# A change to a kernel

A Trainium2 kernel in Tile. Each change is traced through the code before it is run; then its result is given, and at the end why.

## The reference

~~~python
import numpy as np
import jax
import jax.numpy as jnp
def _softmax(x, axis=-1):
    return jax.nn.softmax(x, axis=axis)
def _gelu(x):
    return jax.nn.gelu(x, approximate=True)
def _silu(x):
    return jax.nn.silu(x)
def _sigmoid(x):
    return jax.nn.sigmoid(x)
def _layernorm(x, axis=-1, eps=1e-5):
    m = jnp.mean(x, axis=axis, keepdims=True)
    v = jnp.var(x, axis=axis, keepdims=True)
    return (x - m) / jnp.sqrt(v + eps)
def _scatter_add(tgt, idx, src, axis=0):
    return tgt.at[idx].add(src)
def _segment_sum(src, seg, n):
    return jax.ops.segment_sum(src, seg, n)
kernel_name = 'mk_conv_seq_d2_conv_nchw512_64207e'
def setup_inputs(seed: int = 0):
    np.random.seed(seed)
    _w = jnp.asarray
    def _rec_inputs():
        import jax
        import jax.numpy as jnp
        _gk = jax.random.key(seed)
        x = -0.0002928 + 1 * jax.random.normal(jax.random.fold_in(_gk, 1), (8, 512, 32, 32), jnp.float32)
        return x
    x = _rec_inputs()
    def _L0_conv_setup():
        import jax, jax.numpy as jnp
        import numpy as np
        GROUPS = 8
        N_HEADS = 8
        EPS = 1e-05
        key = jax.random.key(seed)
        ks = jax.random.split(key, 3)
        B, C, H, W = (8, 512, 32, 32)
        x = jax.random.normal(ks[0], (B, C, H, W), dtype=jnp.float32)
        qkv_w = jax.random.normal(ks[1], (3 * C, C), dtype=jnp.float32) * (1.0 / np.sqrt(C))
        proj_w = jax.random.normal(ks[2], (C, C), dtype=jnp.float32) * (1.0 / np.sqrt(C))
        return {'x': x, 'norm_gamma': jnp.ones((C,), jnp.float32), 'norm_beta': jnp.zeros((C,), jnp.float32), 'qkv_w': qkv_w, 'qkv_b': jnp.zeros((3 * C,), jnp.float32), 'proj_w': proj_w, 'proj_b': jnp.zeros((C,), jnp.float32)}
    _L0_conv_all = _L0_conv_setup()
    _L0_conv_in = {k: v for k, v in _L0_conv_all.items() if k in ('norm_gamma', 'norm_beta', 'qkv_w', 'qkv_b', 'proj_w', 'proj_b', )}
    del _L0_conv_all
    def _L1_conv_setup():
        import jax, jax.numpy as jnp
        import numpy as np
        EPS = 1e-05
        GROUPS = 8
        NUM_HEADS = 8
        def _group_norm(x, w, b):
            B, C, H, W = x.shape
            xg = x.reshape(B, GROUPS, -1)
            mean = xg.mean(axis=-1, keepdims=True)
            var = xg.var(axis=-1, keepdims=True)
            xn = ((xg - mean) * jax.lax.rsqrt(var + EPS)).reshape(B, C, H, W)
            return xn * w[None, :, None, None] + b[None, :, None, None]
        key = jax.random.key(seed)
        ks = jax.random.split(key, 6)
        C = 512
        s = 1.0 / np.sqrt(C)
        return {'x': jax.random.normal(ks[0], (8, C, 32, 32), dtype=jnp.float32), 'gn_w': jnp.ones((C,), jnp.float32), 'gn_b': jnp.zeros((C,), jnp.float32), 'wq': jax.random.normal(ks[1], (C, C), jnp.float32) * s, 'bq': jnp.zeros((C,), jnp.float32), 'wk': jax.random.normal(ks[2], (C, C), jnp.float32) * s, 'bk': jnp.zeros((C,), jnp.float32), 'wv': jax.random.normal(ks[3], (C, C), jnp.float32) * s, 'bv': jnp.zeros((C,), jnp.float32), 'wp': jax.random.normal(ks[4], (C, C), jnp.float32) * s, 'bp': jnp.zeros((C,), jnp.float32)}
    _L1_conv_all = _L1_conv_setup()
    _L1_conv_in = {k: v for k, v in _L1_conv_all.items() if k in ('gn_w', 'gn_b', 'wq', 'bq', 'wk', 'bk', 'wv', 'bv', 'wp', 'bp', )}
    del _L1_conv_all
    return {
        "x": x,
        "L0_conv_norm_gamma": _L0_conv_in["norm_gamma"],
        "L0_conv_norm_beta": _L0_conv_in["norm_beta"],
        "L0_conv_qkv_w": _L0_conv_in["qkv_w"],
        "L0_conv_qkv_b": _L0_conv_in["qkv_b"],
        "L0_conv_proj_w": _L0_conv_in["proj_w"],
        "L0_conv_proj_b": _L0_conv_in["proj_b"],
        "L1_conv_gn_w": _L1_conv_in["gn_w"],
        "L1_conv_gn_b": _L1_conv_in["gn_b"],
        "L1_conv_wq": _L1_conv_in["wq"],
        "L1_conv_bq": _L1_conv_in["bq"],
        "L1_conv_wk": _L1_conv_in["wk"],
        "L1_conv_bk": _L1_conv_in["bk"],
        "L1_conv_wv": _L1_conv_in["wv"],
        "L1_conv_bv": _L1_conv_in["bv"],
        "L1_conv_wp": _L1_conv_in["wp"],
        "L1_conv_bp": _L1_conv_in["bp"],
    }
def reference(x, L0_conv_norm_gamma, L0_conv_norm_beta, L0_conv_qkv_w, L0_conv_qkv_b, L0_conv_proj_w, L0_conv_proj_b, L1_conv_gn_w, L1_conv_gn_b, L1_conv_wq, L1_conv_bq, L1_conv_wk, L1_conv_bk, L1_conv_wv, L1_conv_bv, L1_conv_wp, L1_conv_bp):
    import jax
    import jax.numpy as jnp
    def _L0_conv_ref(x, norm_gamma, norm_beta, qkv_w, qkv_b, proj_w, proj_b):
        import jax, jax.numpy as jnp
        import numpy as np
        GROUPS = 8
        N_HEADS = 8
        EPS = 1e-05
        B, C, H, W = x.shape
        nh = N_HEADS
        hd = C // nh
        scale = hd ** (-0.5)
        S = H * W
        xg = x.reshape(B, GROUPS, -1)
        mean = xg.mean(axis=-1, keepdims=True)
        var = xg.var(axis=-1, keepdims=True)
        xn = ((xg - mean) * jax.lax.rsqrt(var + EPS)).reshape(B, C, H, W)
        xn = xn * norm_gamma[None, :, None, None] + norm_beta[None, :, None, None]
        qkv = jnp.einsum('oc,bchw->bohw', qkv_w, xn) + qkv_b[None, :, None, None]
        qkv = qkv.reshape(B, 3, nh, hd, S)
        q, k, v = (qkv[:, 0], qkv[:, 1], qkv[:, 2])
        attn = jax.nn.softmax(jnp.einsum('bhds,bhdt->bhst', q, k) * scale, axis=-1)
        out = jnp.einsum('bhst,bhdt->bhds', attn, v).reshape(B, C, H, W)
        return x + jnp.einsum('oc,bchw->bohw', proj_w, out) + proj_b[None, :, None, None]
    def _L1_conv_ref(x, gn_w, gn_b, wq, bq, wk, bk, wv, bv, wp, bp):
        import jax, jax.numpy as jnp
        import numpy as np
        EPS = 1e-05
        GROUPS = 8
        NUM_HEADS = 8
        def _group_norm(x, w, b):
            B, C, H, W = x.shape
            xg = x.reshape(B, GROUPS, -1)
            mean = xg.mean(axis=-1, keepdims=True)
            var = xg.var(axis=-1, keepdims=True)
            xn = ((xg - mean) * jax.lax.rsqrt(var + EPS)).reshape(B, C, H, W)
            return xn * w[None, :, None, None] + b[None, :, None, None]
        B, C, H, W = x.shape
        n_heads = NUM_HEADS
        d = C // n_heads
        scale = 1.0 / np.sqrt(d)
        x_flat = x.reshape(B, C, H * W).transpose(0, 2, 1)
        xn = _group_norm(x, gn_w, gn_b).reshape(B, C, H * W).transpose(0, 2, 1)
        q = (xn @ wq.T + bq).reshape(B, H * W, n_heads, d)
        k = (xn @ wk.T + bk).reshape(B, H * W, n_heads, d)
        v = (xn @ wv.T + bv).reshape(B, H * W, n_heads, d)
        attn = jnp.einsum('bnhd,bmhd->bhnm', q, k) * scale
        attn = jax.nn.softmax(attn, axis=-1)
        out = jnp.einsum('bhnm,bmhd->bnhd', attn, v).reshape(B, H * W, C)
        out = out @ wp.T + bp
        out = out + x_flat
        return out.transpose(0, 2, 1).reshape(B, C, H, W)
    def _gn(v, G=32, eps=1e-5):
        B_, C_, H_, W_ = v.shape
        g = v.reshape(B_, G, C_ // G, H_, W_)
        m = jnp.mean(g, axis=(2, 3, 4), keepdims=True)
        s = jnp.var(g, axis=(2, 3, 4), keepdims=True)
        return ((g - m) / jnp.sqrt(s + eps)).reshape(v.shape)
    def _ln_c(v, eps=1e-6):
        m = jnp.mean(v, axis=1, keepdims=True)
        s = jnp.var(v, axis=1, keepdims=True)
        return (v - m) / jnp.sqrt(s + eps)
    def _ln_t(v, eps=1e-5):
        m = jnp.mean(v, axis=-1, keepdims=True)
        s = jnp.var(v, axis=-1, keepdims=True)
        return (v - m) / jnp.sqrt(s + eps)
    def _to_tokens(v):
        B_, C_, H_, W_ = v.shape
        return v.reshape(B_, C_, H_ * W_).transpose(0, 2, 1)
    def _from_tokens(t, like):
        B_, C_, H_, W_ = like.shape
        return t.transpose(0, 2, 1).reshape(B_, C_, H_, W_)
    x = _L0_conv_ref(x, L0_conv_norm_gamma, L0_conv_norm_beta, L0_conv_qkv_w, L0_conv_qkv_b, L0_conv_proj_w, L0_conv_proj_b)
    x = _L1_conv_ref(x, L1_conv_gn_w, L1_conv_gn_b, L1_conv_wq, L1_conv_bq, L1_conv_wk, L1_conv_bk, L1_conv_wv, L1_conv_bv, L1_conv_wp, L1_conv_bp)
    return x
~~~

## The kernel

This version passes the check below. Parts that the changes do not touch are left out, as marked.

~~~python
from collections import deque
from contextlib import ExitStack
import concourse.bass as bass
import concourse.tile as tile
from concourse import mybir
from concourse._compat import with_exitstack
from concourse.masks import make_identity
F32 = mybir.dt.float32
BF16 = mybir.dt.bfloat16
I32 = mybir.dt.int32
AF = mybir.ActivationFunctionType
ALU = mybir.AluOpType
# ... lines 13 to 15 left out
DRAM = bass.MemoryType.DRAM
P = 128
B, C, H, W = 8, 512, 32, 32
# ... lines 19 to 24 left out
NC = C // P
NT = S // P
HALF = S // 2
# ... lines 28 to 32 left out
RP = 32
NQ = P // RP
CH = C // 2
A11, S3, A12, A22, S1, S2, S4 = range(7)
NW = 7
K, V, Q, O = range(4)
FACTOR = {1: A11, 2: A12, 3: S4, 4: A22, 5: S1, 6: S2, 7: S3}
ORDER = (1, 5, 6, 2, 7, 3, 4)
OUTER = (1, 2, 6, 5, 7, 3, 4)
LAST_ORDER = (1, 5, 6, 7, 2, 3, 4)
QT = HALF // 2
RING = 6
# ... lines 45 to 53 stand in the diff
    def vec(self, layer, which, cc):
        at = layer * NVEC + which + cc
        return self.vec_sb[:, at : at + 1]
def make_constants(nc, const, env, vecs):
    env.vec_sb = const.tile([P, 2 * NVEC], F32, name="vec_sb")
# ... lines 59 to 62 left out
    for g in range(P // gsize):
        sl = slice(g * gsize, (g + 1) * gsize)
# ... lines 65 to 71 left out
):
# ... lines 73 to 76 left out
    apool = ctx.enter_context(tc.tile_pool(name="apool", bufs=2))
    small = ctx.enter_context(tc.tile_pool(name="small", bufs=2))
    dram = ctx.enter_context(tc.tile_pool(name="dram", bufs=2, space=DRAM))
    wdram = ctx.enter_context(tc.tile_pool(name="wdram", bufs=1, space=DRAM))
# ... lines 81 to 88 left out
    jobs = [(b0 + i, layer) for b0 in range(0, B, 2) for layer in range(2) for i in range(2)]
# ... lines 90 to 92 left out
    def later(delay, fn):
        todo.append((clock[0] + delay, fn))
    def advance(us):
        clock[0] += us
# ... lines 97 to 113 left out
    def raw_block(layer, which, i, j):
        if which == O:
            w, at = wp[layer], 0
        else:
            w, at = wqkv[layer], {Q: 0, K: C, V: 2 * C}[which]
        cols = slice(at + i * CH, at + (i + 1) * CH)
        return w[j * CH : (j + 1) * CH, cols].rearrange("(cc p) o -> p cc o", p=P)
    factors, deep, begins = {}, {}, []
    def load_blocks(w, layer, which):
        for i in range(2):
            for j in range(2):
                nc.sync.dma_start(w[:, 2 * j + i], raw_block(layer, which, i, j))
    def factor(w, part):
        if part == 0:
            nc.vector.tensor_add(w[:, S1], w[:, S3], w[:, A22])
        elif part == 1:
            nc.vector.tensor_sub(w[:, S2], w[:, S1], w[:, A11])
        elif part == 2:
            nc.vector.tensor_sub(w[:, S3], w[:, A11], w[:, S3])
        else:
            nc.vector.tensor_sub(w[:, S4], w[:, A12], w[:, S2])
    def store_factors(w, layer, which):
        keep = wdram.tile([P, NW, 2, CH], F32, name=f"keep_{which}_{layer}")
        for s in (slice(S1, NW), slice(S3, S3 + 1)):
            nc.sync.dma_start(keep[:, s], w[:, s])
        factors[which, layer] = keep
    plan, held, raw = deque(), {}, set()
    def fetch():
        if not plan or len(held) == RING:
            return
        key = plan.popleft()
        n, which, o = key
# ... lines 146 to 152 stand in the diff
                src = raw_block(layer, which, *BLOCK[o])
            else:
                src = factors[which, layer][:, FACTOR[o]]
            nc.sync.dma_start(wide(w), src)
            if which != V:
                raw.add(key)
    def prepare(key):
# ... lines 160 to 162 left out
        n, which, o = key
        w = held[key]
        for part in range(4):
            factor(w, part)
        keep = wdram.tile([P, NW, P], F32, name=f"deep_{which}_{jobs[n][1]}_{o}")
        deep[which, jobs[n][1], o] = keep
        later(1.0, lambda: nc.sync.dma_start(keep, w))
    def deep_round(which, layer):
        box = []
        def start():
            t = acts.tile([P, NW, NW, P], F32, tag="deep", name=f"round_{which}_{layer}")
            box.append(t)
            for i in range(2):
                for j in range(2):
                    nc.sync.dma_start(
                        t[:, 2 * j + i, 0:4, :].rearrange("p (cc h) o -> p cc (h o)", cc=2),
                        raw_block(layer, which, i, j),
# ... lines 180 to 202 stand in the diff
    def wide(w):
        return w.rearrange("p a b -> p (a b)")[:, : 2 * CH].rearrange("p (cc o) -> p cc o", cc=2)
    def x_tile(b):
        xs[b] = xpool.tile([P, NC, S], F32, tag="x", name=f"x_{b}")
# ... lines 207 to 210 left out
    class Norm:
        def __init__(self, n):
            b, layer = jobs[n]
# ... lines 214 to 240 left out
        def sums_alone(self, cc):
            off, mv = self.off[:, cc : cc + 1], self.mv[:, cc, :]
            def first():
# ... lines 244 to 246 left out
            return first, lambda: nc.vector.tensor_scalar(mv, mv, 1.0 / S, None, ALU.mult)
# ... lines 248 to 274 left out
        def factors(self, chunks):
# ... lines 276 to 280 left out
        def apply(self, cc, cols=slice(0, S), scalar=True):
            to_, x, one = xn[0][:, cc, cols], xs[self.b][:, cc, cols], slice(cc, cc + 1)
# ... lines 283 to 290 left out
        def by_products(self, c, half, tag):
            dev = small.tile([P, 1], F32, tag="dev", name=f"dev_{c}", bufs=2)
            one = slice(c, c + 1)
            mean, mul, off = self.mr[:, one, 0], self.mul[:, one], self.off[:, one]
            box = []
            def averages():
                box.append(bank(half, tag, f"pm_{c}")[:, :1])
                nc.tensor.matmul(box[0], env.blk, self.mv[:, one, 0], start=True, stop=True)
            def deviation():
                pm = box.pop()
# ... lines 301 to 305 left out
            def variance():
                box.append(bank(half, tag, f"pvar_{c}")[:, :1])
                nc.tensor.matmul(box[0], env.blk, dev, start=True, stop=True)
            def power():
                nc.vector.tensor_scalar(dev, box.pop(), EPS, None, ALU.add)
# ... lines 311 to 317 left out
    def norm_steps(n):
# ... lines 319 to 321 left out
        def factors():
# ... lines 323 to 333 left out
        steps = [norm.groups, factors] + [lambda cc=cc: norm.apply(cc) for cc in range(NC)]
# ... lines 335 to 354 left out
    def inner_sums(part, direct):
# ... lines 356 to 373 left out
        elif part == 2:
# ... lines 375 to 377 left out
    def chain(product, put5, put, z, y, u, w):
        def step(o):
# ... lines 380 to 382 left out
            elif o == 5:
                put5(w)
            elif o == 6:
                nc.scalar.copy(u, z)
            elif o == 2:
                put(0, 0, y)
            elif o == 7:
                put(1, 1, z)
            elif o == 3:
                put(0, 1, u)
            else:
                put(1, 0, z)
        return step
    def half_phase(n, which, group, order):
        steps = []
        begins.clear()
        for i in range(2):
            by = {b: bank(i, b, f"{b}_{which}_{n}_{i}") for b in ("zyuv", "uvzy")[i]}
            product, put5, put, begin = group(i)
            steps.append(chain(product, put5, put, *(by[b] for b in "zyuv")))
            at = {1: by["z"], 5: by["v"], 2: by["y"]}
            begins.append(lambda o, begin=begin, at=at: begin(o, at[o]))
        thunks = []
        for o in order:
            key = (n, which, o)
            turns = (1, 0) if o == order[-1] and n > 0 else (0, 1)
            def first(o=o, i=turns[0]):
                steps[i](o)
                advance(1.72)
            def second(o=o, key=key, i=turns[1]):
                steps[i](o)
# ... lines 414 to 416 left out
            thunks += [first, second]
        return thunks
    def v_phase(n, order, first=None):
        vt[0] = acts.tile([P, NT, C], F32, tag="v", name=f"v_{n}")
        dst, src = vt[0], xn[0]
        def group(i):
            s5 = epool.tile([P, 2, HALF], F32, tag="e", name=f"s5_{n}_{i}")[:, 0, :]
            begun = []
            def one(o, ps, ti, cc, start):
                w = first[:, FACTOR[o]] if first is not None else wide(held[n, V, o])
                t0 = (2 * i + ti) * P
                nc.tensor.matmul(
                    ps[:, ti * CH : (ti + 1) * CH],
# ... lines 430 to 433 left out
            def begin(o, ps):
                one(o, ps, begun.count(o), 0, o in (1, 5))
                begun.append(o)
# ... lines 437 to 443 left out
            def put(oh, sh, ps):
                t0 = sh * NT // 2 + 2 * i
                to_ = dst[:, t0 : t0 + 2, oh * CH : (oh + 1) * CH]
                if sh == 0:
                    nc.scalar.copy(to_, tokens(ps))
                else:
                    nc.vector.tensor_add(to_, tokens(ps), tokens(s5))
            return product, lambda ps: nc.scalar.copy(s5, ps), put, begin
        return half_phase(n, V, group, order)
    def sums_of_four(r, slots):
        def blk(a, b):
            return r[:, a, b * QT : (b + 1) * QT]
        def first():
            nc.vector.tensor_sub(slots[0], blk(0, 1), blk(0, 0))
            nc.vector.tensor_sub(slots[1], blk(1, 1), slots[0])
        def second():
            nc.vector.tensor_sub(slots[2], blk(1, 1), blk(0, 1))
            nc.vector.tensor_sub(slots[3], blk(1, 0), slots[1])
        return first, second
    class OutputSums:
        def __init__(self, n):
            self.n, self.src, self.at = n, qt[0], {}
        def steps(self, c):
            def first():
# ... lines 468 to 471 left out
                elif c == 3:
# ... lines 473 to 484 left out
                self.pair = sums_of_four(right(self.src, to[0], OUTER[c]), slots)
                self.pair[0]()
            return [first, lambda: self.pair[1]()]
    def deep_phases(n, extra, outs=None, early=()):
        dst = {}
        with_v = n >= DEEP_V
        kinds = ((V,) if with_v else ()) + ((O,) if outs else ()) + (K, Q)
# ... lines 492 to 498 stand in the diff
            for key in keys:
                if key in holds:
                    holds[key] -= 1
                    if holds[key] == 0:
# ... lines 503 to 509 stand in the diff
        def spend(us):
            free_at[0] = max(free_at[0], clock[0]) + us
        def next_work(c, forced=False, limit=None):
            now = clock[0] - began[0] if began else 0.0
            start = max(free_at[0], clock[0])
# ... lines 515 to 533 stand in the diff
                return False
            fn()
            spend(us)
            return True
        def pump(c, limit):
            while free_at[0] < clock[0] + AHEAD and next_work(c, limit=limit):
                pass
        def plan_sums():
            start, combined = out_combines(n - 1, outs)
            c0, c1, c2, c3, c4, c5, c6 = (outs.steps(c) for c in range(7))
            later(6.2, c0[0])
            later(6.9, c0[1])
            for since, by, for_, us, fn in (
# ... lines 547 to 553 left out
            ):
                planned.append((since, by, for_, us, fn))
        def job(which):
            return n - 1 if which == O else n
        fives, unread = {}, []
        def quarter(which, oh, sh):
            if which == V:
                return vt[0][:, 4 * sh : 4 * sh + 4, oh * CH : (oh + 1) * CH]
            return dst[which][:, 2 * oh : 2 * oh + 2, sh * HALF : (sh + 1) * HALF]
        def begin(c):
            which, o = chains[c]
            m = job(which)
            b, layer = jobs[m]
            if o == OUTER[0] and which in (K, Q):
                name = "k" if which == K else "q"
                dst[which] = acts.tile([P, NC, S], F32, tag=name, name=f"{name}_{n}")
                (kt if which == K else qt)[0] = dst[which]
            if c + 2 < len(chains):
                ahead, oo = chains[c + 2]
                prepare((job(ahead), ahead, oo))
            if which == O and not with_v and c in (3, 4):
                soon.extend(outs.steps(c + 2))
            if which == O:
                while any(for_ <= c - base for _, _, for_, _, _ in planned):
                    planned.popleft()[-1]()
            if which == V and c == 1:
                vt[0] = acts.tile([P, NT, C], F32, tag="v", name=f"v_{n}")
            if which == O or o not in PLACE:
                uses = {1: 2, 6: 2, 5: 2, 7: 2}.get(o, 1) if which == O else 2 if o == 1 else 1
                e = p_tile((which, o), f"p_{n}_{c}", uses)
                if which == V:
# ... lines 585 to 595 left out
            taken = {b: bank(half, b, f"{b}d_{n}_{c}")[:, :QT] for b in sorted(names, key="yuvz".index)}
            z, y, u, w = (taken[b] for b in names)
            if which == O:
# ... lines 599 to 612 left out
            def bias(oo):
# ... lines 614 to 616 left out
                if which == O:
# ... lines 618 to 621 left out
                if o == 3:
                    return bias_step[:, layer, int(which == Q), oo : oo + 1]
                return env.vec(layer, BK if which == K else BQ, oc)
            def product(i, ps, start):
                if which == V:
                    for ti in range(2):
                        tokens = slice(ti * P, (ti + 1) * P)
                        nc.tensor.matmul(
                            ps[:, tokens], moving[i][:, tokens], lhs[:, FACTOR[i], :],
# ... lines 631 to 633 left out
                nc.tensor.matmul(
                    ps, lhs[:, FACTOR[i], :], moving[i], start=start, stop=True,
                    skip_group_check=True,
                )
            def put(oo, ph, ps):
                if which == V:
                    nc.scalar.copy(
                        e[:, 2 * ph : 2 * ph + 2, oo * P : (oo + 1) * P],
                        ps.rearrange("p (t c) -> p t c", t=2),
                    )
                    return
                to_ = e[:, oo, ph * QT : (ph + 1) * QT]
                b = bias(oo)
                if ph == 0:
                    if b is None:
                        nc.scalar.copy(to_, ps)
                    else:
                        nc.scalar.activation(to_, ps, AF.Identity, bias=b)
                elif ends and oo == 1:
                    nc.scalar.activation(to_, ps, AF.Identity, bias=b)
                    nc.vector.tensor_add(to_, to_, s5)
                elif b is None:
                    nc.vector.tensor_add(to_, ps, s5)
                else:
                    nc.vector.scalar_tensor_tensor(to_, ps, b, s5, ALU.add, ALU.add)
            return chain(product, lambda ps: nc.scalar.copy(s5, ps), put, z, y, u, w)
        def end(c):
# ... lines 661 to 665 left out
            def add(to_, a, b, frees):
                def go():
                    nc.vector.tensor_add(to_, a, b)
                    let_go((which, frees))
                ready[go] = clock[0] + BEHIND
                outer.append(go)
            if which == V:
                def add_five():
                    unread.remove(c)
                    to_ = p(o)[:, 2:4, :].rearrange("p t (o c) -> p t o c", o=2)
                    five = fives[V, o].rearrange("p (t c) -> p t c", t=2).unsqueeze(2)
                    nc.vector.tensor_add(to_, to_, five.to_broadcast([P, 2, 2, P]))
                def plus(to_, a):
                    def go():
# ... lines 680 to 693 stand in the diff
                }.get(o, ()):
                    plus(*step)
                return
            if which == O:
                b, layer = jobs[m]
                xt = xs[b]
                def more(oh, sh, part, moved=False):
                    cols = slice(sh * HALF, (sh + 1) * HALF)
                    to_ = xt[:, 2 * oh : 2 * oh + 2, cols]
                    def go():
                        if moved:
                            nc.gpsimd.dma_start(to_, p(part), accum_op=ALU.add)
                        else:
                            nc.vector.tensor_add(to_, to_, p(part))
                        let_go((which, part))
                        parts[oh, sh] -= 1
                        waiting[oh, sh] -= 1
                        if layer == 1 and parts[oh, sh] == 0:
                            rows = slice(oh * CH, (oh + 1) * CH)
# ... lines 713 to 716 left out
                    ready[go] = clock[0] + BEHIND
                    if not moved:
                        outer.append(go)
                    elif waiting[oh, sh] == 1:
                        go()
                    else:
                        outer.append(go)
                        free.append(go)
                if o == 1:
                    more(0, 0, 1, m > 0)
                elif o == 2:
                    more(0, 0, 2, True)
                elif o == 6:
                    add(p(6), p(6), p(1), 1)
                    more(0, 1, 6)
                elif o == 5:
                    more(0, 1, 5)
                    more(1, 1, 5, m in (0, 2))
                elif o == 7:
# ... lines 736 to 738 left out
                elif o == 3:
                    more(0, 1, 3, True)
                elif o == 4:
# ... lines 742 to 745 left out
            }.get(o, ()):
                add(p(to_), p(to_), p(a), a)
        live, parts = {}, {(0, 0): 2, (0, 1): 3, (1, 1): 2, (1, 0): 2}
        waiting, free = dict.fromkeys(parts, 0), []
        soon, outer = deque(early), deque()
        def thunk(i, c, j):
            def go():
                if with_v and not began:
                    began.append(clock[0])
                    free_at[0] = clock[0] + TAIL
# ... lines 756 to 759 left out
                if with_v:
                    if chains[c][0] != V and order[j] in (7, 3):
                        spend(0.38)
                    pump(c, limits[i] and clock[0] + limits[i])
                elif order[j] in (7, 3):
                    if soon:
                        soon.popleft()()
                    elif outer:
                        outer.popleft()()
                        while outer and outer[0] in free:
                            outer.popleft()()
                    elif extra and extra[0][0] <= c:
                        extra.popleft()[1]()
                if j == 6:
                    end(c)
# ... lines 775 to 781 stand in the diff
            return 0.446 if chains[c][0] == V else 0.432
        for which, o in chains[:2]:
            prepare((job(which), which, o))
        at = sorted((7 * c + 2 * j, c, j) for c in range(len(chains)) for j in range(7))
        at = [(c, j) for _, c, j in at]
# ... lines 787 to 795 left out
        for c, j in reversed(at):
            limits.append(limit)
            if chains[c][0] != V and (LAST_ORDER if c + 1 == len(chains) else ORDER)[j] == 7:
                limit = takes(c) + SLACK
            if limit is not None:
                limit += takes(c)
        limits.reverse()
# ... lines 803 to 809 stand in the diff
        if o in (4, 5, 6):
            return tx[0][:, {5: 0, 6: 1, 4: 2}[o], :, at]
        rows = 0 if o in (1, 7) else 2
        cols = 2 * sh + (0 if o in (1, 2) else 1)
        return qt[0][:, rows : rows + 2, cols * QT : (cols + 1) * QT]
    def last_sums(sh):
# ... lines 816 to 819 left out
        def second():
# ... lines 821 to 825 left out
        return start, second, third, fourth
    def last_proj(n, w, sh):
        b, layer = jobs[n]
# ... lines 829 to 831 left out
        def product(o, ps, start):
            r = last_right(sh, o)
            for oc in range(2):
                for cc in range(2):
                    nc.tensor.matmul(
                        ps[:, oc * QT : (oc + 1) * QT],
                        w[:, FACTOR[o], cc, oc * P : (oc + 1) * P], r[:, cc, :],
# ... lines 839 to 849 left out
        def put(oh, ph, ps):
            to_ = quarter(oh, ph)
            for a in range(2):
                oc = 2 * oh + a
                nc.vector.scalar_tensor_tensor(
                    to_[:, a], chunks(ps)[:, a], out_bias[:, layer, oc : oc + 1], to_[:, a],
                    ALU.add, ALU.add,
                )
                nc.sync.dma_start(
                    out[b, oc * P : (oc + 1) * P, sh * HALF + ph * QT : sh * HALF + (ph + 1) * QT],
                    to_[:, a],
                )
        step = chain(product, put5, put, z, y, u, w5)
# ... lines 863 to 865 left out
    class Attention:
        def __init__(self, n):
            self.n, self.q, self.k, self.v = n, qt[0], kt[0], vt[0]
            if n + 1 == len(jobs):
# ... lines 870 to 872 left out
            self.steps = [(g, kc) for g in range(len(self.groups)) for kc in range(NT)]
            self.es, self.acc, self.po = {}, {}, {}
            self.summed, self.due = {}, {}
        def scores(self, i, tag="sc"):
            n, q, k = self.n, self.q, self.k
            groups, steps, es = self.groups, self.steps, self.es
            g, kc = steps[i]
            hp, sh = groups[g]
            sc = two_banks(tag, f"sc_{n}_{i}")
            for h in range(2):
                for j in range(2):
                    r = slice(j * HD, (j + 1) * HD)
# ... lines 885 to 894 left out
        def add(self, i):
            g, kc = self.steps[i]
            first = 2 * self.pairs(g)
            if kc < first:
                return
            kc -= first
# ... lines 901 to 904 left out
            elif kc > 1:
# ... lines 906 to 908 left out
        def add_pair(self, i):
            g, kc = self.steps[i]
# ... lines 911 to 916 left out
        def values(self, i):
            n, v = self.n, self.v
            groups, steps, es, po = self.groups, self.steps, self.es, self.po
            g, kc = steps[i]
# ... lines 921 to 926 left out
            for h in range(2):
                r = slice(h * HD, (h + 1) * HD)
# ... lines 929 to 952 left out
        def reduce(self, g):
# ... lines 954 to 968 left out
            r, first = self.r, slice(0, RP)
# ... lines 970 to 972 left out
            box = []
            def gather():
                for i in range(1, NQ):
                    src, to_ = r[i * RP : (i + 1) * RP, 0], r[first, i]
# ... lines 977 to 980 left out
            def invert():
                inv = ri[first].rearrange("p m j b -> p m (j b)")
                nc.vector.tensor_reduce(lt, r[first].rearrange("p a m b -> p m b a"), AX.X, ALU.add)
                nc.vector.reciprocal(inv, lt)
                box.append(apool.tile([P, 2, HALF], F32, tag="rb", name=f"rb_{n}_{g}", bufs=1))
                if ends:
                    for i in range(1, NQ):
                        nc.vector.tensor_copy(
                            ri[i * RP : (i + 1) * RP, :, 0, :], ri[first, :, i * RP // HD, :]
                        )
                else:
# ... lines 992 to 996 left out
                    for j in range(2):
                        nc.sync.dma_start(
                            box[0][j * HD : (j + 1) * HD],
# ... lines 1000 to 1003 left out
            def spread():
                if ends:
                    nc.vector.transpose(
                        box[0].rearrange("p m (b e) -> p m b e", e=RP),
                        ri[:, :, 0, :].unsqueeze(3).to_broadcast([P, 2, RP // 2, RP]),
                    )
            def normalise():
                nc.vector.tensor_mul(place, place, box[0])
# ... lines 1012 to 1024 stand in the diff
                self.values(i - LEAD)
                g, kc = steps[i - LEAD]
                if kc % 2 == 1 and kc < 2 * self.pairs(g):
                    self.add_pair(i - LEAD)
                if i in self.due:
                    self.due.pop(i)()
                if kc == NT - 1:
                    if taken and g + 1 == len(self.groups):
                        self.reduce(g)
# ... lines 1034 to 1041 stand in the diff
        nc.vector.tensor_max(lmax[:, 0, :], lmax[:, 0, :], lmax[:, 1, :])
        worst = small.tile([RP, 2, RP], F32, tag="rt", name="worst", bufs=1)[:, 0, :]
        nc.vector.tensor_copy(worst, lmax[:, 0, :])
        nc.vector.tensor_reduce(worst[:, 0:1], lmax[:, 0, :], AX.X, ALU.max)
# ... lines 1046 to 1050 left out
    def sums(n):
# ... lines 1052 to 1054 left out
        return [start] + [lambda part=part: combine(xn[0], tx[0], part) for part in (1, 2, 3)]
    def out_combines(n, outs):
# ... lines 1057 to 1059 left out
        def part(i):
            return lambda: combine(outs.src, to[0], i)
        return start, [part(i) for i in (1, 2, 3)]
    def out_sums(n, outs):
        start, parts = out_combines(n, outs)
        c0, c1, c2, c3, c4 = (outs.steps(c) for c in range(5))
        steps = c0 + [start] + c3 + c1 + [parts[0]] + c2 + [parts[1]] + c4 + [parts[2]]
        times = (0.1, 1.0, 2.5, 4.5, 5.5, 6.5, 7.5, 8.6, 14.0, 15.8, 16.5, 17.5, 19.2, 21.0)
        for at, step in zip(times, steps):
            later(at, step)
    def deep_steps(n):
        made = []
        def sums_(part, direct):
            if not made:
                made.append(True)
                d = acts.tile([P, 4, 7, QT], F32, tag="deep", name=f"deep_{n}")
                deep_x[0], deep_t[0] = d[:, :, :4, :], d[:, :, 4:, :]
            inner_sums(part, direct)
        return [
            lambda part=part, direct=direct: sums_(part, direct)
            for direct in (True, False) for part in range(4)
        ]
    def extend_plan(n):
        plan.extend((n, V, o) for o in (OUTER_V if n >= DEEP_V else ORDER))
        plan.extend((n - 1, O, o) for o in (OUTER if n >= DEEP_V else ORDER))
        plan.extend((n, which, o) for which in (K, Q) for o in OUTER)
    def make_out_bias(layer):
        rows, bvb = [], []
        def load():
            bvb.append(apool.tile([P, C], F32, tag="px", name=f"bvb_{layer}"))
            nc.sync.dma_start(bvb[0], bv[layer : layer + 1, :].to_broadcast([P, C]))
            for i in range(2):
                rows.append(apool.tile([P, 2, HALF], F32, tag="acc", name=f"rows_{layer}_{i}"))
                nc.sync.dma_start(
                    rows[i],
                    wrows[layer][i * CH : (i + 1) * CH].rearrange("(oc p) c -> p oc c", p=P),
                )
        def add_up(oc):
            r = rows[oc // 2][:, oc % 2, :]
            nc.vector.scalar_tensor_tensor(
                r, r, 1.0, bvb[0], ALU.mult, ALU.mult,
                accum_out=out_bias[:, layer, oc : oc + 1],
            )
            if oc == NC - 1:
                a0 = layer * NVEC + BP
                nc.vector.tensor_add(
                    out_bias[:, layer, :], out_bias[:, layer, :], env.vec_sb[:, a0 : a0 + NC]
                )
                nc.vector.tensor_sub(
                    out_step[:, layer, :], out_bias[:, layer, 0:2], out_bias[:, layer, 2:4]
                )
        return load, [lambda oc=oc: add_up(oc) for oc in range(NC)]
# ... lines 1112 to 1127 left out
    def load_chunk(cc):
        for sh in range(2):
            cols = slice(sh * HALF, (sh + 1) * HALF)
# ... lines 1131 to 1133 left out
    v0 = acts.tile([P, NW, 2, CH], F32, tag="q", name="raw_v0")
    k0 = acts.tile([P, NW, 2, CH], F32, tag="k", name="raw_k0")
    q0 = x_tile(1).rearrange("p a s -> p (a s)")[:, : NW * 2 * CH].rearrange(
        "p (w c o) -> p w c o", w=NW, c=2
# ... lines 1138 to 1141 left out
    load_block(v0, V, 0, 0)
    load_chunk(2)
    load_chunk(3)
    for i, j in ((1, 0), (1, 1), (0, 1)):
        load_block(v0, V, i, j)
    load_blocks(k0, 0, K)
    load_blocks(q0, 0, Q)
# ... lines 1149 to 1151 left out
    first = v_phase(0, (1, 5, 2, 6, 7, 3, 4), v0)
    quarter1, quarter2 = slice(0, QT), slice(QT, HALF)
    left, right_ = slice(0, HALF), slice(HALF, S)
# ... lines 1155 to 1160 left out
        for _ in range(2):
# ... lines 1162 to 1195 left out
    first[0]()
    n2[variance]()
    first[1]()
# ... lines 1199 to 1210 left out
    first[2]()
# ... lines 1212 to 1219 left out
    first[3]()
# ... lines 1221 to 1223 left out
    first[4]()
# ... lines 1225 to 1227 left out
    first[5]()
    combine(xn[0], tx[0], 2)
    for part in (1, 2, 3):
        factor(k0, part)
    factor(v0, 3)
    combine(xn[0], tx[0], 3)
    store_factors(k0, 0, K)
    for layer in range(2):
        for i, which in enumerate((BK, BQ)):
# ... lines 1237 to 1241 left out
    def first_plan():
        plan.extend((0, which, o) for which in (K, Q) for o in OUTER)
        for _ in range(RING):
            fetch()
    for i, step in enumerate(deep_steps(0)):
        later(0.2 + 1.7 * i if i < 4 else 5.2 + 1.7 * i, step)
    later(5.0, first_plan)
    later(21.0, lambda: store_factors(v0, 0, V))
    for thunk in first[6:-1]:
        thunk()
    advance(0.0)
    rest = first[-1:]
    extra = deque((0, lambda part=part: factor(q0, part)) for part in range(4))
    extra.append((1, lambda: store_factors(q0, 0, Q)))
    load, bias_steps = make_out_bias(0)
    extra.append((6, load))
    extra.extend((9, fn) for fn in bias_steps)
    reads, steps = norm_steps(1)
    for n in range(-1, len(jobs)):
# ... lines 1261 to 1267 stand in the diff
                chores[i] = fn
            if last:
                w = last_weights(n)
# ... lines 1271 to 1282 stand in the diff
                if n == 0:
                    for i, fn in zip((3, 3, 4, 5, 6, 8, 10, 11, 12, 13, 15), reads):
                        put(i, fn)
                    at = (22, 30, 34, 35, 37, 38, 41, 44, 47, 50)
                elif n >= DEEP_V:
                    for i, fn in enumerate(reads):
                        put(3 + i, fn)
                    at = (18, 25, 26, 28, 30, 31, 33, 35, 37, 39)
                elif n + 1 == DEEP_V:
                    at = (10, 19, 22, 24, 26, 28, 30, 32, 35, 38)
                for i, fn in zip(at, steps + sums(n + 1)):
# ... lines 1294 to 1304 stand in the diff
                    for _ in range(RING):
                        fetch()
                put(61 if n + 1 < DEEP_V else 56, begin_plan)
            assert max(chores, default=0) < NT * len(att.groups)
            if n + 1 >= DEEP_V and not last:
                outs = OutputSums(n)
# ... lines 1311 to 1322 stand in the diff
                if n + 2 < len(jobs):
                    reads, steps = norm_steps(n + 2)
                att.take(len(att.groups) - 1, both[0])
# ... lines 1326 to 1329 left out
                att = Attention(n + 1)
                att.scores(0)
                att.scores(1)
# ... lines 1333 to 1339 stand in the diff
                for i, fn in enumerate(last_sums(1)):
                    later(7.0 + 0.8 * i, fn)
                later(13.0, judge)
# ... lines 1343 to 1347 left out
            first = v_phase(n + 1, ORDER)
            for thunk in first[:-1]:
                thunk()
            rest = first[-1:]
# ... lines 1352 to 1357 stand in the diff
                    extra.extend((15, fn) for fn in reads)
        both, _ = deep_phases(n + 1, extra, outs, deep_first[:4] if outs else ())
        both[0]()
# ... lines 1361 to 1366 left out
        att = Attention(n + 1)
        att.scores(0)
        att.scores(1)
        banks(1, "two")
        att.scores(2, "po")
# ... lines 1372 to 1377 left out
):
# ... lines 1379 to 1432 left out
    def projections(layer, xn):
# ... lines 1434 to 1437 left out
        for oc in range(NC):
            for which, dst, bias in ((0, q, BQ), (1, k, BK)):
                for sh in range(2):
                    cols = slice(sh * HALF, (sh + 1) * HALF)
# ... lines 1442 to 1465 left out
    def attention(layer, q, k, v):
        for hp in range(HP):
            for qb in range(S // QB):
# ... lines 1469 to 1472 left out
                for ql in range(QPB):
                    q0 = qb * QB + ql * P
                    for j in range(2):
                        rows = slice(j * HD, (j + 1) * HD)
# ... lines 1477 to 1523 left out
        for layer in range(2):
# ... lines 1525 to 1596 left out
~~~

## The check

Each version is built for the chip and then run in the instruction-level simulator with its race detector on. The run must end, and the outputs must be finite and agree with the reference within bounds. A version can fail by a data race, a semaphore race, a deadlock, NaN or inf, wrong values, a read of memory that it has not written, or a refusal by the build. The simulator fills memory that was never written with NaN and refuses most reads of bytes that still belong to an earlier tile. Tile gives a tile its slot at its first write; tiles of one tag take their slots in the order in which the code first writes them, while other ready work may be reordered; a deadlock over slots is found when the kernel is built.

## Change 1, to the kernel above

~~~diff
--- before.py
+++ after.py
@@ -45,9 +45,9 @@
 PARTS = 6
 LANDING = 5
 BLOCK = {1: (0, 0), 2: (0, 1), 4: (1, 1)}
-AHEAD, TAIL, SLACK, BEHIND = 0.8, 12.0, 1.3, 1.2
+AHEAD, TAIL, SLACK, BEHIND, ADD = 0.8, 12.0, 0.6, 1.2, 1.24
 PLACE = {2: (0, 0), 6: (0, 1), 5: (1, 1), 7: (1, 0)}
-DEEP_V = 2
+DEEP_V = 3
 ROUNDS = {0: ((O, 0), (K, 1)), 1: ((V, 1), (Q, 1)), 2: ((O, 1),), 3: ((V, 0),)}
 OUTER_V = (1, 6, 7, 2, 3, 5, 4)
 class Env:
@@ -146,7 +146,7 @@
         layer = jobs[n][1]
         w = epool.tile([P, NW, P], F32, tag="e", name=f"w_{which}_{n}_{o}")
         held[key] = w
-        if (which, layer, o) in deep:
+        if (which, layer, o) in deep and not (which == V and n < DEEP_V):
             nc.sync.dma_start(w, deep[which, layer, o])
         else:
             if o in BLOCK:
@@ -180,23 +180,18 @@
                     )
         def outer_(part):
             factor(box[0][:, :, 0:4, :], part)
-            if part == 3 and (which, layer) == (O, 1):
-                keep = wdram.tile([P, NW, 2, CH], F32, name=f"keep_{which}_{layer}")
-                nc.sync.dma_start(
-                    keep.rearrange("p f c o -> p f (c o)"),
-                    box[0][:, :, 0:4, :].rearrange("p f a o -> p f (a o)"),
-                )
-                factors[which, layer] = keep
+        def store_outer():
+            w = box[0][:, :, 0:4, :].rearrange("p f (c h) o -> p f c (h o)", c=2)
+            store_factors(w, layer, which)
         def inner(part):
             factor(box[0].rearrange("p f a o -> p a f o"), part)
-        def store():
-            keep = wdram.tile([P, NW, NW, P], F32, name=f"deep_{which}_{layer}")
-            nc.sync.dma_start(keep, box[0])
-            for o in OUTER:
-                deep[which, layer, o] = keep[:, FACTOR[o]]
-        steps = [lambda part=part: outer_(part) for part in range(4)]
-        steps += [lambda part=part: inner(part) for part in range(4)]
-        return [start] + steps + [store]
+        def store(o):
+            keep = wdram.tile([P, NW, P], F32, name=f"deep_{which}_{layer}_{o}")
+            nc.sync.dma_start(keep, box[0][:, FACTOR[o]])
+            deep[which, layer, o] = keep
+        first = [lambda part=part: outer_(part) for part in range(4)]
+        second = [lambda part=part: inner(part) for part in range(4)]
+        return start, first, store_outer, second, [lambda o=o: store(o) for o in OUTER]
     def used(key):
         del held[key]
         later(2.5, fetch)
@@ -492,7 +487,7 @@
         chains = [(which, o) for which in kinds for o in (OUTER_V if which == V else OUTER)]
         base = len(OUTER) if with_v else 0
         tiles = {}
-        values, planned = deque(), deque()
+        shared, soonest, values, planned = deque(), deque(), deque(), deque()
         began, free_at, ready = [], [0.0], {}
         holds = {}
         def let_go(*keys):
@@ -503,7 +498,7 @@
                         del holds[key]
         def p_tile(key, name, uses):
             while len(holds) >= PARTS:
-                assert values or outer
+                assert soonest or values or outer
                 next_work(len(chains), True)
             holds[key] = uses
             return epool.tile([P, 2, HALF], F32, tag="e", name=name)
@@ -515,19 +510,23 @@
             room = 9.9 if limit is None else limit - start
             if forced:
                 start = 1e9
+            def fits(queue):
+                return queue and queue[0][0] <= room and ready[queue[0][1]] <= start
             if planned and planned[0][1] <= now and not forced:
                 _, _, _, us, fn = planned.popleft()
-            elif values:
-                if values[0][0] > room or ready[values[0][1]] > start:
-                    return False
-                us, fn = values.popleft()
+            elif fits(shared):
+                us, fn = shared.popleft()
+            elif not shared and fits(soonest):
+                us, fn = soonest.popleft()
             elif planned and planned[0][0] <= now and not forced:
                 _, _, _, us, fn = planned.popleft()
+            elif not shared and not soonest and fits(values):
+                us, fn = values.popleft()
             elif outer:
-                if outer[0] not in free and (room < 1.22 or ready.get(outer[0], 0.0) > start):
+                if outer[0] not in free and (room < ADD or ready.get(outer[0], 0.0) > start):
                     return False
                 fn = outer.popleft()
-                us = 0.0 if fn in free else 1.22
+                us = 0.0 if fn in free else ADD
             elif extra and extra[0][0] <= c - base and room > 0.65:
                 us, fn = 0.65, extra.popleft()[1]
             else:
@@ -680,14 +679,14 @@
                         nc.vector.tensor_add(p(to_), p(to_), p(a))
                         let_go((V, a))
                     ready[go] = clock[0] + BEHIND
-                    values.append((1.22, go))
+                    (soonest if a == 1 else values).append((ADD, go))
                 unread.append(c)
                 if c < 2:
                     add_five()
                     spend(0.72)
                 else:
                     ready[add_five] = clock[0] + BEHIND
-                    values.append((0.72, add_five))
+                    shared.append((0.72, add_five))
                 for step in {
                     6: ((6, 1),), 7: ((7, 6),), 2: ((2, 1),), 3: ((6, 3),), 5: ((6, 5), (5, 7)),
                     4: ((7, 4),),
@@ -775,7 +774,7 @@
                     if c + 1 == len(chains):
                         while outer:
                             outer.popleft()()
-                        assert not values and not planned
+                        assert not shared and not soonest and not values and not planned
                 advance(takes(c))
             return go
         def takes(c):
@@ -803,7 +802,10 @@
         return [thunk(i, c, j) for i, (c, j) in enumerate(at)], plan_sums
     def last_weights(n):
         w = acts.tile([P, NW, 2, CH], F32, tag="deep", name="w_last")
-        nc.sync.dma_start(w, factors[O, jobs[n][1]])
+        layer = jobs[n][1]
+        load_blocks(w, layer, O)
+        for s in (slice(S1, NW), slice(S3, S3 + 1)):
+            nc.sync.dma_start(w[:, s], factors[O, layer][:, s])
         return w
     def last_right(sh, o):
         at = slice(sh * QT, (sh + 1) * QT)
@@ -1012,13 +1014,14 @@
             times = (0.0, 0.2, 7.6, 8.2) if ends else (0.0, 7.6, 7.7, 16.2)
             for at, step in zip(times, (gather, invert, spread, normalise)):
                 later(at, step)
-        def run(self, chores, taken=False):
+        def run(self, chores, moves, taken=False):
             steps = self.steps
             self.add(1)
             self.add(2)
             self.values(0)
-            if 2 in chores:
-                chores[2]()
+            for at in (chores, moves):
+                if 2 in at:
+                    at[2]()
             for i in range(3, len(steps) + LEAD):
                 if i < len(steps):
                     self.scores(i)
@@ -1034,8 +1037,9 @@
                     else:
                         self.finish(g)
                     advance(0.85)
-                if i in chores:
-                    chores[i]()
+                for at in (chores, moves):
+                    if i in at:
+                        at[i]()
                 advance(1.71)
     def judge():
         nc.vector.tensor_max(lmax, lmax, rmax)
@@ -1261,7 +1265,7 @@
         last = n + 1 == len(jobs)
         outs = None
         if n >= 0:
-            chores = {}
+            chores, moves = {}, {}
             def put(i, fn):
                 while i in chores:
                     i += 1
@@ -1271,12 +1275,22 @@
                 for i, fn in enumerate(last_sums(0)):
                     put(49 + 3 * i, fn)
             else:
-                for at, made in zip((2, 25), ROUNDS.get(n, ())):
-                    first, *made, store = deep_round(*made)
-                    put(at, first)
-                    for i, fn in enumerate(made):
-                        put(at + 4 + i, fn)
-                    put(at + 12, store)
+                at = 2 if n < 2 else 9
+                for made in ROUNDS.get(n, ()):
+                    load, first, store_outer, second, stores = deep_round(*made)
+                    moves[at] = load
+                    at += 4
+                    for i, fn in enumerate(first):
+                        put(at + i, fn)
+                    at += 4
+                    if made in ((O, 1), (V, 1)):
+                        moves[at] = store_outer
+                        at += 4
+                    for i, fn in enumerate(second):
+                        put(at + i, fn)
+                    for i, fn in enumerate(stores):
+                        moves[at + 4 + 2 * i] = fn
+                    at += 18
                 for i, (_, fn) in enumerate(extra):
                     put(2 + i, fn)
                 at = (10, 19, 22, 24, 26, 28, 36, 39, 42, 45)
@@ -1294,11 +1308,10 @@
                     put(i, fn)
                 deep_first = deep_steps(n + 1)
                 if n + 1 >= DEEP_V:
-                    late = (49, 50, 51, 53, 54, 55, 57, 58)
-                    for at, fn in zip(late if n == 1 else (41, 43, 45, 47, 49, 51, 53, 55), deep_first):
+                    for at, fn in zip((41, 43, 45, 47, 49, 51, 53, 55), deep_first):
                         put(at, fn)
                 else:
-                    for at, fn in zip((52, 54, 57, 59), deep_first[4:]):
+                    for at, fn in zip((57, 58, 59, 60), deep_first[4:]):
                         put(at, fn)
                 def begin_plan():
                     extend_plan(n + 1)
@@ -1311,12 +1324,8 @@
                 ahead = deque()
                 if jobs[n][1] == 1 and jobs[n][0] + 2 < B:
                     ahead.append((11, lambda b=jobs[n][0] + 2: (x_tile(b), load_x(b))))
-                if n == 1:
-                    load, bias_steps = make_out_bias(1)
-                    ahead.append((8, load))
-                    ahead.extend((11, fn) for fn in bias_steps)
                 both, plan_sums = deep_phases(n + 1, ahead, outs)
-                att.run(chores, True)
+                att.run(chores, moves, True)
                 extra = ahead
                 plan_sums()
                 banks(0, "one")
@@ -1333,7 +1342,7 @@
                 banks(1, "two")
                 att.scores(2, "po")
                 continue
-            att.run(chores)
+            att.run(chores, moves)
             banks(0, "one")
             banks(1, "one")
             if last:
@@ -1352,6 +1361,10 @@
             extra = deque()
             if jobs[n][1] == 1 and jobs[n][0] + 2 < B:
                 extra.append((11, lambda b=jobs[n][0] + 2: (x_tile(b), load_x(b))))
+            if n == 1:
+                load, bias_steps = make_out_bias(1)
+                extra.append((8, load))
+                extra.extend((11, fn) for fn in bias_steps)
             if n + 2 < len(jobs):
                 reads, steps = norm_steps(n + 2)
                 if n + 2 <= DEEP_V:
~~~

### Trace

1. Hunks in order.
 - Constants: SLACK 1.3 to 0.6, new ADD = 1.24, DEEP_V 2 to 3.
 - `fetch`: a V weight of a job below DEEP_V ignores `deep`.
 - `deep_round`: returns five parts. `store_outer` writes `factors`, `store(o)` writes seven DRAM tiles.
 - `deep_phases`: one queue `values` becomes `shared`, `soonest`, `values`. The assert in `p_tile`, the order in `next_work` and the last assert follow.
 - `last_weights`: raw blocks plus two slices of stored factors, tag "deep".
 - `run`: a second dictionary `moves`.
 - Main loop: rounds placed by running `at`; `deep_first` slots altered; `make_out_bias(1)` moved to the non-deep path.

2. Which jobs change path? `jobs` is (0,0),(1,0),(0,1),(1,1),(2,0)... With DEEP_V = 3 only job 2, layer 1, changes: its V goes through `v_phase(2, ORDER)` after attention 1. Its weights are planned as (2,V,ORDER), (1,O,ORDER), (2,K/Q,OUTER). Orders 1, 2, 4 come from `raw_block`. Orders 3, 5, 6, 7 need `factors[V,1]` at S4=6, S1=4, S2=5, S3=1.

3. Does `factors[V,1]` exist by then, with those bytes? Round 1 is `((V,1),(Q,1))`, at = 2: `moves[2]` load, outer factors at 6..9, `moves[10]` store_outer because (V,1) is listed, inner factors at 14..17, stores at `moves[18..30]`. `store_factors` writes `slice(S1, NW)` = 4..6 and slot 1, exactly the four that are read. `begin_plan` is put at 61. The entry is made well before.

4. Is the view legal? `box[0][:, :, 0:4, :]` is [128,7,4,128]; `(c h) o -> c (h o)` with c=2 gives [128,7,2,256], h step 128 and o step 1, so they merge. `keep[:, s]` is [128,3,2,256] and then [128,1,2,256]. Shapes agree. Inner part 2 overwrites index 1 of the inner axis, but it is issued at 16, after the store at 10, and the tile dependency holds it behind the DMA's read.

5. Per-order stores: `box[0][:, FACTOR[o]]` is [128,7,128], equal to `keep` [P,NW,P]. The name `deep_{which}_{layer}_{o}` is the one `prepare` uses. Can both make one key in a bufs=1 pool? `raw.add` needs the key absent from `deep` and which not V. `first_plan` holds K and Q of layer 0 only; the rounds make O0, K1, V1, Q1, O1, V0. O0 is stored at 14..26 of n=0 and fetched from 61; K1 at 40..52; Q1 at 44..56 of n=1, fetched from 61. O1, with at = 9, has outer 13..16, store_outer 17, inner 21..24 and stores 25..37; `begin_plan` is at 56. V0 is stored at 21..33 of n=3 and fetched from 56. Disjoint, each before its first fetch.

6. Do entries of `moves` overwrite each other? n=0: 2, 14..26 even, 28, 40..52 even. n=1: 2, 10, 18..30, 32, 44..56. No repeats, all below 64. `run` starts its loop at 3 and handles 2 separately, so none is skipped.

7. Does linear probing in `put` break the order? The rounds are put first into empty slots, so their outer and inner steps land exactly. For n=0 the reads land at 3,4,5,14..21 if nothing is left in `extra`, and `groups` at 22. A later start never lands before an earlier item that probed past it, so norm order is kept. The sums end by about 50 for n=0 and 47 for n=1; `deep_first[4:]` starts at 57, after the last round store at 52 or 56. The "deep" tile of job n+1 therefore follows all issued reads of the round tile.

8. Are the norm reads of job 3 issued once and after x_1 is final? At n=1, `n + 2 <= DEEP_V` is 3 <= 3, so they go to `extra` at c >= 15 of `deep_phases(2)`. In the non-V branch `extra` is popped only when `soon` and `outer` are empty, and the O adds (c 0..6) lie ahead. At n=2 the `n + 1 == DEEP_V` branch puts no reads; leftovers are put from 2 on, before `groups` at 10. At n=3 the reads of job 4 are put as before. Once each.

9. `make_out_bias(1)` in `extra` at 8 and 11: it takes one "px" and two "acc" tiles. If bias steps were left over into attention 2, its `add` would want "acc" tiles too. From c=11 to 20 there are two openings per chain, about twenty, against some ten to fifteen adds, and FIFO puts four bias steps before the reads. They should finish there. The first use of `out_bias` for layer 1 is O of job 2 in `deep_phases(3)`, later.

10. Does the queue split break the V sums? Order 1,6,7,2,3,5,4. `soonest` gets (6,1),(2,1); `values` gets (7,6),(6,3),(6,5),(5,7),(7,4). Required: (6,1) before (7,6); (7,6) before (6,3), (6,5) and (5,7); (6,5) before (5,7); (5,7) before (7,4); each `add_five` before its product is read. `elif not shared and not soonest and fits(values)` gives the first, FIFO gives the next three, and `not shared` gives the last since `add_five` is queued before its plus steps. (2,1) touches only p(2) and p(1), so moving it ahead is harmless. Product 1 has two uses, both in `soonest`, and stays held until both have run.

11. Can `assert soonest or values or outer` fail with only `shared` left? `add_five` as printed releases no hold, so such a state would need six holds with no pending releaser. Pending parts 3 and 4 each have a queued step after their `end`; part 1 gets its two at the ends of products 6 and 2. No certain failure is seen. Forced calls use room 9.9 and start 1e9, so every queue fits. When `values` does not fit, `outer` may go first; that holds O, K or Q adds on other tiles. Lines 585 to 595, which use `unread`, are left out.

12. Do the queues drain before the last assert? V ends at chain 6 of 28. `limit` leaves `takes(c) + SLACK` plus 0.43 per further product, so room above 1.24 appears between 7-products. After the last 7, limit is None and room is 9.9. The smaller SLACK only narrows openings, although the schedule cannot be replayed fully with lines left out.

13. O of job 1 on the non-V path: `more(0, 0, 1, m > 0)` is now moved there, a gpsimd accumulate DMA. The Trainium skill's DMA page says an accumulating DMA must come from GpSimd and must wait for other accesses of the same bytes; the tile dependencies on x supply those waits. fp32 to fp32, no cast. The loop `while outer and outer[0] in free` handles deferred ones.

14. `last_weights`: `load_blocks` writes slots 0..3, with raw A21 in slot 1; then the stored S3 goes over slot 1 and S1, S2, S4 into 4..6. All seven are written. Two DMAs on one queue write slot 1, and by the same DMA page queue order does not order them; the overlap on tile `w` is a WAW dependency that gets a semaphore wait. `factors[O,1]` exists from n=2 because `made in ((O, 1), (V, 1))`.

15. Space: no SBUF tile grows; the new tiles are in DRAM. No PSUM tag changes.

16. Weighing: data, order and lifetimes close on the printed lines. The riskiest new access is job 2's V read of `factors[V,1]`, closed by `moves[at] = store_outer` at 10. What remains is slot order in "e" and "acc" and the build-time asserts, which depend partly on lines left out. The forecast is a pass.

Verdict before the run: it passes the check (chance of passing: 77 in 100).

### Result

The version passed the check.

## Why change 1 passed

A near version gave wrong values:

~~~text
output 0 (8, 512, 32, 32): relative error 2.771e-02 (under 2e-2 is asked for); farthest at (0, 400, 16, 25): 0.06740109622478485 for 0.505699872970581
~~~

From that version to this one (the hunks that bear on the fault; 3 others are left out):

~~~diff
--- before.py
+++ after.py
@@ -147,5 +147,5 @@
         w = epool.tile([P, NW, P], F32, tag="e", name=f"w_{which}_{n}_{o}")
         held[key] = w
-        if (which, layer, o) in deep:
+        if (which, layer, o) in deep and not (which == V and n < DEEP_V):
             nc.sync.dma_start(w, deep[which, layer, o])
         else:
@@ -181,11 +181,7 @@
         def outer_(part):
             factor(box[0][:, :, 0:4, :], part)
-            if part == 3 and (which, layer) == (O, 1):
-                keep = wdram.tile([P, NW, 2, CH], F32, name=f"keep_{which}_{layer}")
-                nc.sync.dma_start(
-                    keep.rearrange("p f c o -> p f (c o)"),
-                    box[0][:, :, 0:4, :].rearrange("p f a o -> p f (a o)"),
-                )
-                factors[which, layer] = keep
+        def store_outer():
+            w = box[0][:, :, 0:4, :].rearrange("p f (c h) o -> p f c (h o)", c=2)
+            store_factors(w, layer, which)
         def inner(part):
             factor(box[0].rearrange("p f a o -> p a f o"), part)
@@ -194,7 +190,7 @@
             nc.sync.dma_start(keep, box[0][:, FACTOR[o]])
             deep[which, layer, o] = keep
-        steps = [lambda part=part: outer_(part) for part in range(4)]
-        steps += [lambda part=part: inner(part) for part in range(4)]
-        return start, steps, [lambda o=o: store(o) for o in OUTER]
+        first = [lambda part=part: outer_(part) for part in range(4)]
+        second = [lambda part=part: inner(part) for part in range(4)]
+        return start, first, store_outer, second, [lambda o=o: store(o) for o in OUTER]
     def used(key):
         del held[key]
@@ -1277,11 +1276,20 @@
                     put(49 + 3 * i, fn)
             else:
-                for at, made in zip((2, 28) if n < 2 else (9,), ROUNDS.get(n, ())):
-                    load, make, stores = deep_round(*made)
+                at = 2 if n < 2 else 9
+                for made in ROUNDS.get(n, ()):
+                    load, first, store_outer, second, stores = deep_round(*made)
                     moves[at] = load
-                    for i, fn in enumerate(make):
-                        put(at + 4 + i, fn)
+                    at += 4
+                    for i, fn in enumerate(first):
+                        put(at + i, fn)
+                    at += 4
+                    if made in ((O, 1), (V, 1)):
+                        moves[at] = store_outer
+                        at += 4
+                    for i, fn in enumerate(second):
+                        put(at + i, fn)
                     for i, fn in enumerate(stores):
-                        moves[at + 12 + 2 * i] = fn
+                        moves[at + 4 + 2 * i] = fn
+                    at += 18
                 for i, (_, fn) in enumerate(extra):
                     put(2 + i, fn)
~~~

Moving `DEEP_V` from 2 to 3 sends job 2, which is batch 0 at layer 1, through `v_phase`. That phase reads each fetched V weight as `wide(held[n, V, o])`: the first 512 floats as two rows of raw or outer-factor weights.

Round 1 has by then filled `deep[V, 1, o]`, whose tiles hold inner factors. There index 1 of the inner axis is no longer the raw quarter, because `nc.vector.tensor_sub(w[:, S3], w[:, A11], w[:, S3])` overwrote it.

`and not (which == V and n < DEEP_V)` keeps that layout away from `wide`. `store_outer` supplies the orders 3, 5, 6 and 7 that the guard sends to `factors[V, 1]`.

The near version had `DEEP_V = 3`, stored the V tiles at `moves` 40 to 52, and began fetching at 61 with the bare `in deep` test. One quarter in four of every V weight was then wrong but finite. Its farthest error lies in batch 0, `(0, 400, 16, 25)`, as expected for job 2, with relative error 2.771e-02. The rule comes from the code: one lookup served two layouts.

On a chip. No chip run of this version is shown, and a pass in the simulator leaves that open.

The trace in hindsight. Steps 2 and 3 decided it: the V weights of job 2 come from raw blocks and from `factors[V,1]`, stored at 10 and fetched from 61. The slots recount correctly: 18..30 and 44..56 for round 1, reads at 3, 4, 5, 14..21. The gap is one of reason: step 1 notes that the fetch ignores `deep`, but no step says that a deep tile read through `wide` has a wrong quarter, the fault seen nearby. Step 16 ranks the read of `factors[V,1]` as riskiest instead. Steps 11 and 12 rested partly on left-out lines, and step 9 on a guessed count of adds; the pass settles those doubts for the simulator.

To carry over. When a threshold moves a job to another phase, check for each cached weight it fetches that the stored layout is the one that phase's view reads, and that the alternative cache entry is written before the first fetch.
